# A change to a kernel

A Trainium2 kernel in raw Bass. Each change is traced through the code before it is run; then its result is given, and at the end why.

## The inputs

The reference program's inputs, by name, type and shape:

~~~text
x: float32 [32, 64, 256]
ctx_512: float32 [32, 1601, 64]
L0_xattn_Wq: float32 [256, 256]
L0_xattn_Wkv_expand: float32 [512, 64]
L0_xattn_Wout: float32 [256, 256]
L0_attn_Wq: float32 [256, 2048]
L0_attn_Wk: float32 [256, 512]
L0_attn_Wv: float32 [256, 512]
L0_attn_Wo: float32 [2048, 256]
L0_ffn_norm_w: float32 [256]
L0_ffn_w_gv: float32 [2048, 256]
L0_ffn_w_out: float32 [256, 1024]
~~~

## The kernel

This version passes the check below. Parts that the changes do not touch are left out, as marked.

~~~python
from contextlib import ExitStack
import numpy as np
import concourse.bass as bass
from concourse import mybir
F32 = mybir.dt.float32
F32R = mybir.dt.float32r
BF16 = mybir.dt.bfloat16
F16 = mybir.dt.float16
ALU = mybir.AluOpType
ACT = mybir.ActivationFunctionType
AX = mybir.AxisListType
ADD_ALL = bass.bass_isa.ReduceOp.add
P = 128
BATCH, SQ, D = 32, 64, 256
L = 64
ROWS = BATCH * SQ
TILES = ROWS // P
CT = 4
CHUNKS = TILES // CT
CR = CT * P
CB = CR // SQ
KD = D // P
XH, XD = 16, 16
OCT = 8
HQ = 4
XV = XD + 1
AH, AG, AD = 16, 4, 128
PAIRS = AH // 2
GH = AH // AG
FH = 4 * D
FK = FH // P
HALF = FH // 2
EPS = 1e-5
QB = 127.0
STEP, INV, WORTH = 0, 1, 2
BASE = 1536
ROUND = 1.5 * 2.0 ** 23 + 0x6600
PIECE = 512
U = 4
UNITS = TILES // 2
LATE = 3 * CT // 2 - 2
SLOTS = 3 * CT
def build(nc, x, ctxT, x_wqT, x_wkT, x_wvT, x_woutT, a_wq, a_wk, a_wv, a_wo, f_norm, f_wgvT, f_woutT,
          c_ident, c_causal, c_cosq, c_cosk, out):
    es = ExitStack()
    with es:
        def sb(name, shape, dt=F32):
            return es.enter_context(nc.sbuf_tensor(name, shape, dt))
        def sem(name):
            return es.enter_context(nc.semaphore(name))
        xres = sb("xres", [P, TILES, D])
        ident = sb("ident", [P, P])
        ident_bf = sb("ident_bf", [P, P], BF16)
        ident_h = sb("ident_h", [P, P], F16)
# ... lines 55 to 60 left out
        unround_bias = sb("unround_bias", [P, 1])
# ... lines 62 to 88 left out
        with ExitStack() as p1:
            def sb1(name, shape, dt=F32):
                return p1.enter_context(nc.sbuf_tensor(name, shape, dt))
# ... lines 92 to 103 left out
        with ExitStack() as p2:
            def sb2(name, shape, dt=F32):
                return p2.enter_context(nc.sbuf_tensor(name, shape, dt))
            kT = sb2("kT", [P, AG, CR])
            v_sb = sb2("v_sb", [P, CT, AG * AD])
            oT_hi = sb2("oT_hi", [P, 2, GH, CR], F32R)
            oT_lo = sb2("oT_lo", [P, 2, GH, CR], F32R)
            norm_w = sb2("norm_w", [P, D])
            uT_sb = sb2("uT_sb", [P, SLOTS, D], BF16)
            rowx = sb2("rowx", [P, 3, TILES])
            rowf = sb2("rowf", [P, U, 4])
        with ExitStack() as p3:
            def sb3(name, shape, dt=F32):
                return p3.enter_context(nc.sbuf_tensor(name, shape, dt))
            silu = sb3("silu", [P, 2, HALF])
            hid = sb3("hid", [P, 2, FH])
            hidr = sb3("hidr", [P, 2, FH])
            hidT = sb3("hidT", [P, 2, FH], BF16)
        psum = es.enter_context(nc.psum_tensor("psum", [P, 8, 512], F32))
# ... lines 123 to 209 left out
        p2_x = sem("p2_residual_updated")
# ... lines 211 to 214 left out
        p3_f = sem("p3_factor_steps")
        p3_t = sem("p3_rows_rounded")
        p3_qT = sem("p3_rows_transposed")
        p3_qe = sem("p3_rowsT_in_sbuf")
        p3_gv = sem("p3_gate_value_ready")
        p3_sg = sem("p3_silu_ready")
        p3_h = sem("p3_hidden_ready")
        p3_hm = sem("p3_hidden_max_ready")
        p3_t2 = sem("p3_first_half_rounded")
        p3_t3 = sem("p3_second_half_rounded")
        p3_hT = sem("p3_hidden_transposed")
        p3_he = sem("p3_hiddenT_in_sbuf")
        p3_o = sem("p3_down_ready")
        p3_r = sem("p3_residual_steps")
        p3_y = sem("p3_output_ready")
        qT1 = qT_sb[:, :].rearrange("p (m r) -> p m r", m=KD)
# ... lines 231 to 238 left out
        def bank(i, n=1):
            return psum[:, i:i + n, :].rearrange("p b n -> p (b n)")
        def f32(ap):
            return ap.bitcast(F32)
        w_slices = [wgv[:, 0, :].bitcast(F32)[:, 0:2 * PIECE],
# ... lines 244 to 246 left out
        def has(c, o):
            return not isinstance(c, int) or 0 <= c * CT + o < TILES
        def attended(c, i, first):
            if i < 2:
                return [] if first else [(c - 1, AG - 1, i % 2)]
            return [(c, i // 2 - 1, i % 2)]
        def o_rows(t, g, s, e):
            rows = t[:, g % 2, :, :].rearrange("p h (s t e q) -> p s e t h q", s=2, t=2, e=2)
            return rows[:, s, e, :, :, :]
        def projected(c, i, first):
            if i < 4 and first:
                return [], []
            b, g = (c - 1, AG - 2 + i // 2) if i < 4 else (c, i // 2 - 2)
            h = GH * g + 2 * (i % 2)
            return ([(b, h), (b, h + 1)], []) if i == 3 else ([(b, h)], [(b, h + 1)])
        def centred_at(d):
            return 3 * (d - LATE) - 2
        def rounded_at(d):
            return 3 * (d - LATE)
        def turned_at(d):
            return max(2, 3 * (d - LATE) + 1)
        def unit_banks(d):
            return 2 if d < LATE else 6
        def k_on_p(w):
            return w.rearrange("(k p) n -> p k n", p=P)
        gv_flat = f_wgvT.rearrange("(p k) n -> p (k n)", p=P)
        fo_flat = f_woutT.rearrange("(p k) n -> p (k n)", p=P)
        wq_d, wk_d, wv_d, wo_d, gv_d, fo_d = (k_on_p(w) for w in (a_wq, a_wk, a_wv, a_wo, f_wgvT, f_woutT))
        def cols(dram, sbuf_list, k, n0):
            return dram[:, k, n0:n0 + PIECE], [t[:, k, n0:n0 + PIECE] for t in sbuf_list]
# ... lines 277 to 279 left out
        N_Q_K_V = len(att_pieces)
        att_pieces += [(wo_d[:, h:h + 2, :],
                        [t[:, h:h + 2, :].rearrange("p h n -> p (h n)") for t in (wo_hi, wo_lo)])
                       for h in range(0, AH, 2)]
        mlp_pieces = [(*cols(gv_d, (wgv,), k, n), 0) for k in range(KD) for n in range(0, 2 * FH, PIECE)]
        mlp_pieces += [(fo_d[:, k:k + 2, :], [wdown[:, k:k + 2, :].rearrange("p k n -> p (k n)")], 1)
                       for k in range(0, FK, 2)]
        N_ATT, N_MLP = len(att_pieces), len(mlp_pieces)
        CHUNK_PIECES = N_ATT // CHUNKS
        def low_half(ap):
            return ap.bitcast(F16).rearrange("p (n two) -> p n two", two=2)[:, :, 0]
        def turn_rounded(dst, src):
            return nc.tensor.matmul(dst, low_half(src), ident_h[:, :], start=True, stop=True)
        def transpose(dst, src, idn):
            return nc.tensor.matmul(dst, src, idn, start=True, stop=True, is_transpose=True)
        block = es.enter_context(nc.Block())
        @block.sync
        def _(sp):
            def load_x(c):
                sp.dma_start(xres[:, c * CT:(c + 1) * CT, :],
                             x_d[:, c * CT:(c + 1) * CT, :]).then_inc(s_x[c], 16)
            def load_piece(i):
                if i >= 2:
                    sp.wait_ge(s_pieceused, i - 1)
                dst, src = stage[:, i % 2, :], (att_pieces + mlp_pieces)[i][0]
                if len(src.shape) == 3:
                    dst = dst.rearrange("p (k n) -> p k n", k=src.shape[1])
                sp.dma_start(dst, src).then_inc(s_piece[i % 2], 16)
            def load_ctx(c):
                if c >= 2:
                    sp.wait_ge(p1_v, c - 1)
                for r in range(2):
                    sp.dma_start(ctx_c[r * L:(r + 1) * L, c % 2, :], ctxT[:, c * CR:(c + 1) * CR]).then_inc(s_ctx[c % 2], 16)
            def spread_k(c):
                sp.wait_ge(p1_ke, c + 1)
                if c == 1:
                    sp.wait_ge(s_kzero, 1)
                for half in range(2):
                    bs = slice(half * CB // 2, (half + 1) * CB // 2)
                    for h in range(OCT):
                        rows = slice(h * XD, (h + 1) * XD)
                        sp.dma_start(kbd[rows, c % 2, bs, :, h % HQ, :], kraw[rows, bs, :, :]).then_inc(p1_kbd[half], 16)
            def load_slices(c):
                if c >= 1:
                    sp.wait_ge(s_abs, c * 2)
                for w, flat in zip(w_slices, (gv_flat, fo_flat)):
                    n = w.shape[1]
                    sp.dma_start(w, flat[:, c * n:(c + 1) * n]).then_inc(s_fpiece, 16)
            sp.dma_start(xres[:, 0:2, :], x_d[:, 0:2, :]).then_inc(s_x0, 16)
            sp.dma_start(xwq_raw, k_on_p(x_wqT)).then_inc(s_wq, 16)
            sp.dma_start(xres[:, 2:CT, :], x_d[:, 2:CT, :]).then_inc(s_x[0], 16)
            sp.wait_ge(s_ident, 16)
            for dst, src in ((causal, c_causal), (cosq, c_cosq), (cosk, c_cosk)):
                sp.dma_start(dst[:, :], src).then_inc(s_const, 16)
            for h in range(2):
                for m in range(KD):
# ... lines 336 to 358 left out
            for i in range(N_ATT, N_ATT + N_MLP):
                load_piece(i)
            sp.wait_ge(p1_x, TILES)
            sp.dma_start(norm_w[:, :], f_norm.to_broadcast([P, D])).then_inc(s_norm, 16)
            for it in range(TILES):
                sp.wait_ge(p3_y, it + 1)
                sp.dma_start(out_d[:, bass.ds(it, 1), :], xres[:, bass.ds(it, 1), :]).then_inc(s_out, 16)
            sp.wait_ge(s_out, 16 * TILES)
        @block.gpsimd
        def _(pool):
            nc.gpsimd.memset(on_sb[:, 0, :], 0.0).then_inc(s_spare, 1)
            pool.wait_ge(s_power, 1)
            def inv_root(use, c, ready, n_uses=1):
                pool.wait_ge(s_mv, ready)
                sl = slice(c * CT, (c + 1) * CT)
                nc.gpsimd.tensor_tensor(rstd[:, use:use + n_uses, sl], veps[:, use:use + n_uses, sl],
                                        power[:, 0:n_uses * CT].rearrange("p (u t) -> p u t", u=n_uses),
                                        ALU.pow).then_inc(s_rstd, 1)
            def split(i):
                hi, lo = att_pieces[i][1]
                pool.wait_ge(s_piece[i % 2], 16 * (i // 2 + 1))
                nc.gpsimd.tensor_scalar(hi, stage[:, i % 2, :], 1.0, None, ALU.mult).then_inc(s_psplit, 1)
                pool.wait_ge(s_psplit, i + 1)
                nc.gpsimd.tensor_tensor(lo, stage[:, i % 2, :], f32(hi), ALU.subtract).then_inc(s_pieceused, 1)
            for half, (ready, done) in enumerate(((s_mv0, s_rstd0), (s_mv, s_rstd))):
                pool.wait_ge(ready, 1)
                two = slice(2 * half, 2 * half + 2)
                nc.gpsimd.tensor_tensor(rstd[:, 0, two], veps[:, 0, two], power[:, 0:2], ALU.pow).then_inc(done, 1)
            nc.gpsimd.memset(kbd[:, 1, :, :, :, :], 0.0).then_inc(s_kzero, 1)
            for c in range(CHUNKS):
                for i in range(CHUNK_PIECES):
# ... lines 390 to 392 left out
                    if i == 3 and c == 1:
                        inv_root(1, 0, 4)
            pool.wait_ge(p1_s, TILES)
            inv_root(1, 1, 6)
            pool.wait_ge(s_abs, 2 * CHUNKS)
            nc.gpsimd.partition_all_reduce(wtot[:, :, :].rearrange("p w c -> p (w c)"),
                                           wabs[:, :, :].rearrange("p w c -> p (w c)"),
                                           P, ADD_ALL).then_inc(s_tot, 1)
            pool.wait_ge(s_scale, 1)
            for i, (src, (dst,), which) in enumerate(mlp_pieces):
                n, b = N_ATT + i, (N_ATT + i) % 2
                if i == 2 or i == 4:
                    inv_root(1, 1 + i // 2, 6 + i // 2)
                pool.wait_ge(s_piece[b], 16 * (n // 2 + 1))
                st = stage[:, b, :]
                nc.gpsimd.tensor_scalar(st, st, winv[:, which:which + 1], 1.0,
                                        ALU.mult, ALU.min).then_inc(s_pq, 1)
                pool.wait_ge(s_pq, 2 * i + 1)
                nc.gpsimd.tensor_scalar(st, st, -1.0, ROUND, ALU.max, ALU.add).then_inc(s_pq, 1)
                pool.wait_ge(s_pq, 2 * i + 2)
                nc.gpsimd.tensor_scalar(dst, st, -ROUND, None, ALU.add).then_inc(s_pieceused, 1)
            pool.wait_ge(s_norm, 16)
            def round_half(t):
                pool.wait_ge(p3_f, 3 * t + 2)
                if t >= 2:
                    pool.wait_ge(p3_hT, t - 1)
                nc.gpsimd.tensor_scalar(hidr[:, t % 2, HALF:FH], hid[:, t % 2, HALF:FH],
                                        rowf[:, t % U, INV:INV + 1], ROUND, ALU.mult, ALU.add).then_inc(p3_t3, 1)
            def weigh_rows(t):
                i = t % 2
                pool.wait_ge(p3_n, t + 1)
                nc.gpsimd.tensor_tensor(u_sb[:, i, :], u_sb[:, i, :], norm_w[:, :],
                                        ALU.mult).then_inc(p3_u, 1)
                nc.gpsimd.tensor_scalar(ln_sb[:, i, :], xres[:, t, :], mv[:, t, 0:1], rstd[:, 2, t:t + 1],
                                        ALU.subtract, ALU.mult).then_inc(p3_r, 1)
                pool.wait_ge(p3_r, 2 * t + 1)
                nc.gpsimd.tensor_tensor(xres[:, t, :], xres[:, t, :], ln_sb[:, i, :],
                                        ALU.add).then_inc(p3_r, 1)
            for c in range(CHUNKS - 1):
                inv_root(2, c, 2 * CHUNKS + c + 1, n_uses=2)
                for o in range(CT):
                    weigh_rows(c * CT + o)
            for t in range(TILES):
                round_half(t)
                if t == 3:
                    inv_root(2, CHUNKS - 1, 3 * CHUNKS, n_uses=2)
                for d in (UNITS - 2, UNITS - 1):
                    if t == centred_at(d):
                        weigh_rows(2 * d)
                        weigh_rows(2 * d + 1)
        @block.scalar
        def _(act):
            for r in range(2):
                act.dma_start(ctx_c[r * L:(r + 1) * L, 0, :], ctxT[:, 0:CR]).then_inc(s_ctx[0], 16)
            for r in range(2):
                act.dma_start(xwk[r * L:(r + 1) * L, :], x_wkT).then_inc(s_wk, 16)
            act.dma_start(ident[:, :], c_ident).then_inc(s_ident, 16)
            nc.scalar.preload_act_table(ACT.Exp)
            def k_heads(c, banks, bs, heads):
                for h in heads:
                    last = nc.scalar.activation(
                        kbd[:, c % 2, bs, :, h, :].rearrange("p b m k -> p m b k"),
                        bank(banks, 2).rearrange("p (m b k) -> p m b k", m=KD, b=CB)[:, :, bs, :],
                        ACT.Identity, scale=own[:, h:h + 1])
                return last
            def k_front(c):
                act.wait_ge(p1_k, c + 1)
                if c >= 2:
                    for half in range(2):
                        act.wait_ge(p1_kbd[half], (c - 1) * OCT * 16)
                nc.scalar.copy(kraw[:, :, :, :].rearrange("p b m k -> p m b k"),
                               bank(2, 2).rearrange("p (m b k) -> p m b k", m=KD, b=CB)).then_inc(p1_ke, 1)
# ... lines 465 to 476 left out
            def h_front(c):
                act.wait_ge(p1_hT, c + 1)
                nc.scalar.copy(hT_hi[:, :, :], bank(2, 2)).then_inc(p1_hi, 1)
            def h_front_2(c, banks=0):
                act.wait_ge(p2_hT, c + 1)
                nc.scalar.copy(hT_hi[:, :, :], bank(banks, 2)).then_inc(p2_hi, 1)
            def q_front(c):
                act.wait_ge(p1_q, c + 1)
                nc.scalar.mul(qT_sb[:, :], bank(2, 2), XD ** -0.5).then_inc(p1_qe, 1)
            def evacuate_probs(c, o):
                act.wait_ge(p1_pT, c * CT + o + 1)
                nc.scalar.copy(pT_sb[:, o % 2, :], bank(4, 2)).then_inc(p1_pe, 1)
            def evacuate_oT(c, o):
                act.wait_ge(p1_oT, c * CT + o + 1)
                nc.scalar.copy(xoT[:, :, :], psum[:, 7, D:2 * D]).then_inc(p1_oe, 1)
            def phase_1(c, more):
                for j in range(CT):
# ... lines 494 to 510 left out
            def first_h(half, turned, done):
                rows = slice(half * 2 * P, (half + 1) * 2 * P)
                act.wait_ge(turned, 1)
                nc.scalar.copy(hT_hi[:, :, rows], bank(2 + half).rearrange("p (k r) -> p k r", k=KD)).then_inc(done, 1)
            def first_q(half, projected, done):
                rows = slice(half * 2 * P, (half + 1) * 2 * P)
                act.wait_ge(projected, 1)
                nc.scalar.mul(qT1[:, :, rows], bank(6 + half).rearrange("p (m r) -> p m r", m=KD),
                              XD ** -0.5).then_inc(done, 1)
# ... lines 520 to 539 left out
            def v_front(c, j):
                act.wait_ge(p2_v, c * CT + j + 1)
                nc.scalar.copy(v_sb[:, j, :], bank(j % 2)).then_inc(p2_ve, 1)
            def evacuate_o(c, g, s, e):
                act.wait_ge(p2_o, (c * AG + g) * 2 + s + 1)
                nc.scalar.copy(o_rows(oT_hi, g, s, e),
                               bank(4 + e).rearrange("p (t h q) -> p t h q", t=2, h=GH)).then_inc(p2_oh, 1)
            def sum_slices(c):
                act.wait_ge(s_fpiece, c * 32 + 32)
                for i, w in enumerate(w_slices):
                    nc.scalar.activation(w, w, ACT.Abs, accum_out=wabs[:, i, c:c + 1]).then_inc(s_abs, 1)
            def evacuate_yT(c):
                act.wait_ge(p2_y, c + 1)
                nc.scalar.copy(yT_sb[:, :, :], bank(6, 2)).then_inc(p2_ye, 1)
            def round_unit(d):
                act.wait_ge(p3_rf, 3 * d + 2)
                if d == 0:
                    act.wait_ge(s_pieceused, N_ATT + N_MLP)
                else:
                    act.wait_ge(p3_qT, d)
                for i in range(2):
                    t = 2 * d + i
                    nc.scalar.activation(ur_sb[:, i, :], u_sb[:, i, :], ACT.Identity, bias=round_bias[:, 0:1],
                                         scale=rowx[:, INV, t:t + 1]).then_inc(p3_t, 1)
            def evacuate_unit(d):
                act.wait_ge(p3_qT, d + 1)
                t = 2 * d % SLOTS
                if 2 * d >= SLOTS:
                    act.wait_ge(p3_gv, 2 * (t + 2))
                nc.scalar.activation(uT_sb[:, t:t + 2, :], bank(unit_banks(d)), ACT.Identity,
                                     bias=unround_bias[:, 0:1]).then_inc(p3_qe, 1)
            def gate(t, h):
                act.wait_ge(p3_gv, 2 * t + h + 1)
                if t >= 1:
                    act.wait_ge(p3_h, 2 * t + h - 1)
                nc.scalar.activation(silu[:, h, :], bank(2 * h), ACT.Silu,
                                     scale=rowx[:, WORTH, t:t + 1]).then_inc(p3_sg, 1)
            def round_hidden(t):
                act.wait_ge(p3_f, 3 * t + 2)
                if t >= 2:
                    act.wait_ge(p3_hT, t - 1)
                nc.scalar.activation(hidr[:, t % 2, 0:HALF], hid[:, t % 2, 0:HALF], ACT.Identity,
                                     bias=round_bias[:, 0:1],
                                     scale=rowf[:, t % U, INV:INV + 1]).then_inc(p3_t2, 1)
            def evacuate_hiddenT(t):
                act.wait_ge(p3_hT, t + 1)
                if t >= 2:
                    act.wait_ge(p3_o, t - 1)
                nc.scalar.activation(hidT[:, t % 2, :], bank(4, 2), ACT.Identity,
                                     bias=unround_bias[:, 0:1]).then_inc(p3_he, 1)
            def phase_3(part):
                for j in part:
                    if 1 <= j < TILES:
                        round_hidden(j - 1)
                    if j >= 2:
                        evacuate_hiddenT(j - 2)
                    if j == TILES:
                        round_hidden(j - 1)
                    if j + 1 < TILES:
                        gate(j + 1, 0)
                        gate(j + 1, 1)
                    for d in range(LATE, UNITS):
                        if j == turned_at(d):
                            evacuate_unit(d)
                    for d in range(LATE + 1, UNITS):
                        if j == rounded_at(d):
                            round_unit(d)
# ... lines 607 to 636 left out
                phase_2(it, False, True)
            phase_2(CHUNKS - 1, False, False)
            for j in range(CT):
                evacuate_o(CHUNKS - 1, AG - 1, j // 2, j % 2)
            nc.scalar.preload_act_table(ACT.Silu)
            phase_3([-1, 0])
            round_hidden(0)
            evacuate_yT(CHUNKS - 1)
            gate(2, 0)
            gate(2, 1)
            phase_3(range(2, TILES + 2))
        @block.vector
        def _(dve):
# ... lines 650 to 656 left out
            def chunk_stats(use, first, n):
                tile_stats(first)
                joined_stats(use, first, n)
            def tile_stats(first):
                for j in range(CT):
                    nc.vector.bn_stats(bn[:, j, :], xres[:, first + j, :]).then_inc(s_stat, 1)
            def joined_stats(use, first, n):
                dve.wait_ge(s_stat, n * 2 * CT + CT)
# ... lines 665 to 673 left out
                nc.vector.tensor_scalar(mv[:, bass.ds(first, CT), :], mv_c[:, :, :],
                                        1.0, None, ALU.mult).then_inc(s_mv, 1)
            def normalise(use, it, done):
                for j in range(CT):
                    nc.vector.tensor_scalar(hn[:, j, :], xres[:, it * CT + j, :],
                                            mv[:, it * CT + j, 0:1], rstd[:, use, bass.ds(it * CT + j, 1)],
                                            ALU.subtract, ALU.mult).then_inc(done, 1)
            def per_head(ap, n):
                return ap.unsqueeze(2).to_broadcast([P, ap.shape[1], n])
            def low_half(hi_ready, lo_ready, banks, c):
                dve.wait_ge(hi_ready, c + 1)
                nc.vector.tensor_tensor(hT_lo[:, :, :].rearrange("p k r -> p (k r)"), bank(banks, 2),
                                        f32(hT_hi[:, :, :]).rearrange("p k r -> p (k r)"),
                                        ALU.subtract).then_inc(lo_ready, 1)
            def normalise_o(c, o):
                n, i = c * CT + o, o % 2
                pv = psum[:, 6, 0:XH * XV].rearrange("p (h v) -> p h v", h=XH)
                dve.wait_ge(p1_o, n + 1)
                nc.vector.reciprocal(small[:, 2 + i, :], pv[:, :, XD]).then_inc(p1_rc, 1)
                dve.wait_ge(p1_rc, n + 1)
                nc.vector.tensor_tensor(on_sb[:, i, :].rearrange("p (h v) -> p h v", h=XH),
                                        pv[:, :, 0:XD], per_head(small[:, 2 + i, :], XD),
                                        ALU.mult).then_inc(p1_on, 1)
            def add_cross(c, o):
                n = c * CT + o
                dve.wait_ge(p1_y, n + 1)
                nc.vector.tensor_tensor(xres[:, n, :], xres[:, n, :], psum[:, 7, 0:D],
                                        ALU.add).then_inc(p1_x, 1)
            def new_rows_stats(c, n):
                dve.wait_ge(p1_x, c * CT + CT)
                nc.vector.memset(carrier[:, 1:2], 0.0)
                chunk_stats(1, c * CT, n)
            def per_batch(cos):
                return cos[:, :].unsqueeze(1).to_broadcast([P, CB, SQ])
            def evacuate_k(c, g, banks=0):
                dve.wait_ge(p2_k, c * AG + g + 1)
                nc.vector.tensor_tensor(kT[:, g, :].rearrange("p (b k) -> p b k", b=CB),
                                        bank(banks + g % 2).rearrange("p (b k) -> p b k", b=CB),
                                        per_batch(cosk), ALU.mult).then_inc(p2_ke, 1)
            def evacuate_q(c, h):
                dve.wait_ge(p2_q, c * AH + h + 1)
                nc.vector.tensor_tensor(qT2[:, h % 2, :, :],
                                        bank(h % 2).rearrange("p (b k) -> p b k", b=CB),
                                        per_batch(cosq), ALU.mult).then_inc(p2_qe, 1)
# ... lines 718 to 752 left out
            def first_stats(half, loaded, steps, ready):
# ... lines 754 to 762 left out
                nc.vector.tensor_scalar(veps[:, 0, two], mv_c[:, two, 1], 1.0, EPS, ALU.mult, ALU.add)
                nc.vector.tensor_scalar(mv[:, two, :], mv_c[:, two, :], 1.0, None, ALU.mult).then_inc(ready, 1)
            def first_normalise(half, ready):
                dve.wait_ge(ready, 1)
                for j in (2 * half, 2 * half + 1):
                    nc.vector.tensor_scalar(hn[:, j, :], xres[:, j, :], mv[:, j, 0:1], rstd[:, 0, j:j + 1],
                                            ALU.subtract, ALU.mult).then_inc(p1_hn, 1)
            def first_low(half, hi_ready, lo_ready):
                rows = slice(half * 2 * P, (half + 1) * 2 * P)
                dve.wait_ge(hi_ready, 1)
                nc.vector.tensor_tensor(hT_lo[:, :, rows], bank(2 + half).rearrange("p (k r) -> p k r", k=KD),
                                        f32(hT_hi[:, :, rows]), ALU.subtract).then_inc(lo_ready, 1)
# ... lines 775 to 778 left out
            nc.vector.tensor_reduce(own[:, :], ident[:, :].rearrange("p (m h d) -> p h m d", m=KD, h=HQ),
                                    AX.XY, ALU.add).then_inc(s_own, 1)
            dve.wait_ge(s_wqhi, 1)
            nc.vector.tensor_tensor(xwq_lo[:, :, :], xwq_raw, f32(xwq_hi[:, :, :]),
# ... lines 783 to 798 left out
            def o_low(c, g, s, e):
                dve.wait_ge(p2_oh, (c * AG + g) * CT + 2 * s + e + 1)
                nc.vector.tensor_tensor(o_rows(oT_lo, g, s, e),
                                        bank(4 + e).rearrange("p (t h q) -> p t h q", t=2, h=GH),
                                        f32(o_rows(oT_hi, g, s, e)), ALU.subtract).then_inc(p2_ol, 1)
            def weight_scales():
                dve.wait_ge(s_tot, 1)
                nc.vector.tensor_copy(ident_h[:, :], ident[:, :]).then_inc(s_ident_h, 1)
                nc.vector.tensor_reduce(wmean[:, :], wtot[:, :, :], AX.X, ALU.add).then_inc(s_set_dve, 1)
                dve.wait_ge(s_set_dve, 4)
                for i, n in enumerate((2 * FH * D, FH * D)):
                    last = nc.vector.tensor_scalar(wscale[:, i:i + 1], wmean[:, i:i + 1], 1.0 / n, 1e-5,
                                                   ALU.mult, ALU.max)
                last.then_inc(s_set_dve, 1)
                dve.wait_ge(s_set_dve, 5)
                nc.vector.reciprocal(winv[:, :], wscale[:, :]).then_inc(s_scale, 1)
            def update_residual(c):
                dve.wait_ge(p2_yt, c + 1)
                for j in range(CT):
                    n = c * CT + j
                    nc.vector.tensor_tensor(xres[:, n, :], xres[:, n, :],
                                            psum[:, 6 + j // 2, (j % 2) * D:(j % 2 + 1) * D],
                                            ALU.add).then_inc(p2_x, 1)
            def mlp_stats(c):
                dve.wait_ge(p2_x, c * CT + CT)
                nc.vector.memset(carrier[:, 2:3], 0.0)
                chunk_stats(2, c * CT, c + 2 * CHUNKS)
            def centre_unit(d):
                dve.wait_ge(s_rstd, d * 2 // CT + 2 * CHUNKS + 1)
                if d >= 1:
                    dve.wait_ge(p3_t, 2 * d)
                for i in range(2):
                    t = 2 * d + i
                    nc.vector.tensor_scalar(u_sb[:, i, :], xres[:, t, :], mv[:, t, 0:1],
                                            rstd[:, 3, t:t + 1], ALU.subtract,
                                            ALU.mult).then_inc(p3_n, 1)
            def unit_factors(d):
                two = slice(2 * d, 2 * d + 2)
                for i in range(2):
                    dve.wait_ge(p3_u, 2 * d + i + 1)
                    nc.vector.tensor_reduce(rowx[:, STEP, 2 * d + i:2 * d + i + 1], u_sb[:, i, :],
                                            AX.X, ALU.max, apply_absolute_value=True).then_inc(p3_um, 1)
                dve.wait_ge(p3_um, 2 * d + 2)
                nc.vector.tensor_scalar(rowx[:, STEP, two], rowx[:, STEP, two], 1e-5, 1.0 / QB,
                                        ALU.max, ALU.mult).then_inc(p3_rf, 1)
                dve.wait_ge(p3_rf, 3 * d + 1)
                nc.vector.reciprocal(rowx[:, INV, two], rowx[:, STEP, two]).then_inc(p3_rf, 1)
                nc.vector.tensor_scalar(rowx[:, WORTH, two], rowx[:, STEP, two], wscale[:, 0:1], None,
                                        ALU.mult).then_inc(p3_rf, 1)
            def hidden(t, h):
                dve.wait_ge(p3_sg, 2 * t + h + 1)
                if t >= 2:
                    dve.wait_ge(p3_t2, t - 1)
                    dve.wait_ge(p3_t3, t - 1)
                hs = slice(h * HALF, (h + 1) * HALF)
                nc.vector.scalar_tensor_tensor(hid[:, t % 2, hs], bank(2 * h + 1), rowx[:, WORTH, t:t + 1],
                                               silu[:, h, :], ALU.mult, ALU.mult).then_inc(p3_h, 1)
            def hidden_max(t):
                dve.wait_ge(p3_h, 2 * t + 2)
                nc.vector.tensor_reduce(rowf[:, t % U, STEP:STEP + 1], hid[:, t % 2, :],
                                        AX.X, ALU.max, apply_absolute_value=True).then_inc(p3_hm, 1)
            def hidden_factors(t):
                f = rowf[:, t % U, :]
                dve.wait_ge(p3_hm, t + 1)
                nc.vector.tensor_scalar(f[:, STEP:STEP + 1], f[:, STEP:STEP + 1], 1e-5, 1.0 / QB,
                                        ALU.max, ALU.mult).then_inc(p3_f, 1)
                dve.wait_ge(p3_f, 3 * t + 1)
                nc.vector.reciprocal(f[:, INV:INV + 1], f[:, STEP:STEP + 1]).then_inc(p3_f, 1)
                nc.vector.tensor_scalar(f[:, WORTH:WORTH + 1], f[:, STEP:STEP + 1], wscale[:, 1:2], None,
                                        ALU.mult).then_inc(p3_f, 1)
            def finish(t):
                dve.wait_ge(p3_o, t + 1)
                dve.wait_ge(p3_r, 2 * t + 2)
                dve.wait_ge(p3_f, 3 * t + 3)
                nc.vector.scalar_tensor_tensor(xres[:, t, :], psum[:, 7, 0:D], rowf[:, t % U, WORTH:WORTH + 1],
                                               xres[:, t, :], ALU.mult, ALU.add).then_inc(p3_y, 1)
            def phase_3(part):
                for j in part:
                    if j < TILES:
                        hidden(j, 0)
                        hidden(j, 1)
                        hidden_max(j)
                    if j >= 3:
                        finish(j - 3)
                    if j < TILES:
                        hidden_factors(j)
                    if j == 3:
                        mlp_stats(CHUNKS - 1)
                    for d in range(LATE + 2, UNITS):
                        if j == centred_at(d):
                            centre_unit(d)
                        if j == centred_at(d) + 1:
                            unit_factors(d)
            def phase_2(c, first, more):
                sc = s2_sb.rearrange("p (b k) -> p b k", b=CB)
                ps = bank(3).rearrange("p (b k) -> p b k", b=CB)
                for i in range(PAIRS):
# ... lines 896 to 912 left out
                    dve.wait_ge(p2_e, n + 1)
                    nc.vector.tensor_reduce(small[:, 5, 0:CB], sc, AX.X, ALU.add).then_inc(p2_rs, 1)
                    dve.wait_ge(p2_rs, 2 * n + 1)
                    nc.vector.reciprocal(small[:, 6, 0:CB], small[:, 5, 0:CB]).then_inc(p2_rs, 1)
# ... lines 917 to 969 left out
            for j in range(CT):
                o_low(CHUNKS - 1, AG - 1, j // 2, j % 2)
            phase_3([0])
            unit_factors(LATE + 1)
            phase_3([1])
            update_residual(CHUNKS - 1)
            phase_3(range(2, TILES + 3))
        @block.tensor
        def _(pe):
            def three_passes(dst, w_hi, w_lo, m_hi, m_lo, k, nk=KD):
                nc.tensor.matmul(dst, w_hi, m_hi, start=k == 0, stop=False)
                nc.tensor.matmul(dst, w_lo, m_hi, start=False, stop=False)
                return nc.tensor.matmul(dst, w_hi, m_lo, start=False, stop=k == nk - 1)
            def transpose_rows(c, banks, normalised, done):
                for j in range(CT):
                    pe.wait_ge(normalised, c * CT + j + 1)
                    for k in range(KD):
                        last = transpose(psum[:, banks + k, j * P:(j + 1) * P], hn[:, j, k * P:(k + 1) * P],
                                         ident[:, :])
                last.then_inc(done, 1)
            def k_front(c, banks=2):
                pe.wait_ge(s_ctx[c % 2], (c // 2 + 1) * 16 * 2)
                for m in range(KD):
                    rows = slice(m * L, (m + 1) * L)
                    last = nc.tensor.matmul(bank(banks + m), xwk[rows, m * P:(m + 1) * P], ctx_c[rows, c % 2, :],
                                            start=True, stop=True)
                last.then_inc(p1_k, 1)
            def v_front(c, banks=2):
                w_par = xwv[:, :].rearrange("p (g e v) -> p e g v", e=2, v=XD)
                for q in range(CB // 2):
                    for r in range(2):
                        b, rows = r * (CB // 2) + q, slice(r * L, (r + 1) * L)
                        for e in range(2):
                            last = nc.tensor.matmul(
                                psum[e * SQ:(e + 1) * SQ, banks + r, q * P:(q + 1) * P],
                                ctx_c[rows, c % 2, b * SQ:(b + 1) * SQ], w_par[rows, e, :, :], start=True, stop=True,
                                skip_group_check=True)
                last.then_inc(p1_v, 1)
            def q_front(c):
                pe.wait_ge(p1_lo, c + 1)
                for m in range(KD):
                    ms = slice(m * P, (m + 1) * P)
                    for k in range(KD):
                        last = three_passes(bank(2 + m), xwq_hi[:, k, ms], xwq_lo[:, k, ms],
                                            hT_hi[:, k, :], hT_lo[:, k, :], k)
                last.then_inc(p1_q, 1)
            def transpose_probs(c, o):
                n = c * CT + o
                pe.wait_ge(p1_p, n + 1)
                if has(c, o - 1):
                    pe.wait_ge(p1_pe, n)
                else:
                    pe.wait_ge(p1_ve, 1)
                for g in range(OCT):
                    last = transpose(psum[:, 4 + g // 4, (g % 4) * P:(g % 4 + 1) * P],
                                     sc_sb[:, o % 2, g * P:(g + 1) * P], ident[:, :])
                last.then_inc(p1_pT, 1)
# ... lines 1027 to 1041 left out
            def transpose_o(c, o):
                n = c * CT + o
                pe.wait_ge(p1_on, n + 1)
                if has(c, o - 1):
                    pe.wait_ge(p1_x, n)
                for k in range(KD):
                    last = transpose(psum[:, 7, D + k * P:D + (k + 1) * P],
                                     on_sb[:, o % 2, k * P:(k + 1) * P], ident[:, :])
                last.then_inc(p1_oT, 1)
            def project(c, o):
                pe.wait_ge(p1_oe, c * CT + o + 1)
                if c == 0 and o == 0:
                    pe.wait_ge(s_wout, 16 * KD)
                for k in range(KD):
                    last = nc.tensor.matmul(psum[:, 7, 0:D], xoT[:, k, :], xwout[:, k, :],
                                            start=k == 0, stop=k == KD - 1)
                last.then_inc(p1_y, 1)
# ... lines 1059 to 1070 left out
            def v_front_2(c, j):
                pe.wait_ge(p2_qe, c * AH + j + 3)
                rs = slice(j * P, (j + 1) * P)
                for k in range(KD):
                    last = three_passes(bank(j % 2), hT_hi[:, k, rs], hT_lo[:, k, rs],
                                        wkv_hi[:, 1, k, :], wkv_lo[:, 1, k, :], k)
                last.then_inc(p2_v, 1)
# ... lines 1078 to 1156 left out
            def first_rows(half, done):
                for j in (2 * half, 2 * half + 1):
                    pe.wait_ge(p1_hn, j + 1)
                    for k in range(KD):
                        last = transpose(psum[:, 2 + half, k * 2 * P + (j % 2) * P:k * 2 * P + (j % 2 + 1) * P],
                                         hn[:, j, k * P:(k + 1) * P], ident[:, :])
                last.then_inc(done, 1)
            def first_q(half, ready, done):
                rows = slice(half * 2 * P, (half + 1) * 2 * P)
                pe.wait_ge(ready, 1)
                for m in range(KD):
                    ms = slice(m * P, (m + 1) * P)
                    for k in range(KD):
                        last = three_passes(psum[:, 6 + half, m * 2 * P:(m + 1) * 2 * P], xwq_hi[:, k, ms],
                                            xwq_lo[:, k, ms], hT_hi[:, k, rows], hT_lo[:, k, rows], k)
                last.then_inc(done, 1)
# ... lines 1173 to 1204 left out
            def project_o(c, h):
                g = h // GH
                pe.wait_ge(p2_ol, (c * AG + g) * CT + CT)
                for m in range(KD):
                    ms = slice(m * P, (m + 1) * P)
                    last = three_passes(bank(6 + m), wo_hi[:, h, ms], wo_lo[:, h, ms],
                                        oT_hi[:, g % 2, h % GH, :], oT_lo[:, g % 2, h % GH, :], h, AH)
                if h == AH - 1:
                    last.then_inc(p2_y, 1)
            def transpose_y(c):
                pe.wait_ge(p2_ye, c + 1)
                for j in range(CT):
                    for m in range(KD):
                        last = transpose(psum[:, 6 + j // 2, (j % 2) * D + m * P:(j % 2) * D + (m + 1) * P],
                                         yT_sb[:, m, j * P:(j + 1) * P], ident[:, :])
                last.then_inc(p2_yt, 1)
            def turn_unit(d):
                pe.wait_ge(s_ident_h, 1)
                pe.wait_ge(p3_t, 2 * d + 2)
                if d > LATE:
                    pe.wait_ge(p3_qe, d)
                elif d < LATE:
                    pe.wait_ge(p2_pe, (d // 2 + 2) * PAIRS + 2 * (d % 2))
# ... lines 1228 to 1232 left out
            def gate_value(t, h):
                if h == 0:
                    pe.wait_ge(p3_qe, t // 2 + 1)
                if t >= 1:
                    pe.wait_ge(p3_h, 2 * t + h - 1)
                for b, c0 in ((2 * h, FH), (2 * h + 1, 0)):
                    c0 += h * HALF
                    for k in range(KD):
                        last = nc.tensor.matmul(bank(b), uT_sb[:, t % SLOTS, k * P:(k + 1) * P],
                                                wgv[:, k, c0:c0 + HALF],
                                                start=k == 0, stop=k == KD - 1)
                last.then_inc(p3_gv, 1)
            def transpose_hidden(t):
                pe.wait_ge(p3_t2, t + 1)
                if t >= 1:
                    pe.wait_ge(p3_he, t)
                for k in range(FK):
                    if k == FK // 2:
                        pe.wait_ge(p3_t3, t + 1)
                    last = turn_rounded(psum[:, 4 + k // 4, (k % 4) * P:(k % 4 + 1) * P],
                                        hidr[:, t % 2, k * P:(k + 1) * P])
                last.then_inc(p3_hT, 1)
            def down(t):
                pe.wait_ge(p3_he, t + 1)
                if t >= 1:
                    pe.wait_ge(p3_y, t)
                else:
                    pe.wait_ge(p2_x, TILES)
                for k in range(FK):
                    last = nc.tensor.matmul(psum[:, 7, 0:D], hidT[:, t % 2, k * P:(k + 1) * P],
                                            wdown[:, k, :], start=k == 0, stop=k == FK - 1)
                last.then_inc(p3_o, 1)
            def phase_3(part):
                for j in part:
                    if j + 1 < TILES:
                        gate_value(j + 1, 0)
                        gate_value(j + 1, 1)
                    if j < TILES:
                        transpose_hidden(j - 1)
                    down(j - 2)
                    if j == TILES:
                        transpose_hidden(j - 1)
                    for d in range(LATE, UNITS):
                        if j == turned_at(d):
                            turn_unit(d)
            def phase_2(c, first, more):
                for i in range(PAIRS):
# ... lines 1280 to 1295 left out
                    if i == 4 and not first:
                        pe.wait_ge(p2_x, c * CT)
                    for b, h in early:
                        project_o(b, h)
# ... lines 1300 to 1327 left out
                    if i == 0 and c >= 2:
                        pe.wait_ge(p3_qe, 2 * c - 3)
                    if i == 2 and c >= 2:
                        pe.wait_ge(p3_qe, 2 * c - 2)
                    for j in range(CT):
                        last = transpose(psum[:, 2, j * P:(j + 1) * P],
# ... lines 1334 to 1378 left out
def _constants():
    f32 = np.float32
    keys, parts = np.arange(SQ), np.arange(P)
    causal = np.where(keys[None, :] <= (parts % SQ)[:, None], 0.0, -(2.0 - 2.0 ** -7) * 2.0 ** 127).astype(f32)
    inv = (f32(1.0) / f32(10000.0) ** (np.arange(0, AD, 2, dtype=f32) / f32(AD))).astype(f32)
    freqs = keys.astype(f32)[None, :] * np.concatenate([inv, inv])[:, None]
    cos = np.cos(freqs).astype(f32)
    return {"c_ident": np.eye(P, dtype=f32), "c_causal": causal, "c_cosq": cos,
            "c_cosk": (cos * f32(2.0 * AD ** -0.5)).astype(f32)}
def kernel(x, ctx_512, L0_xattn_Wq, L0_xattn_Wkv_expand, L0_xattn_Wout, L0_attn_Wq, L0_attn_Wk, L0_attn_Wv,
# ... lines 1389 to 1410 left out
    args = [nc.dram_tensor(k, v.shape, F32, kind="ExternalInput").ap() for k, v in arrays.items()]
    out = nc.dram_tensor("out", (ROWS, D), F32, kind="ExternalOutput").ap()
# ... lines 1413 to 1416 left out
~~~

## The check

Each version is built for the chip and then run in the instruction-level simulator with its race detector on. The run must end, and the outputs must be finite and agree with the reference within bounds. A version can fail by a data race, a semaphore race, a deadlock, NaN or inf, wrong values, a read of memory that it has not written, or a refusal by the build. The simulator fills memory that was never written with NaN and refuses most reads of bytes that still belong to an earlier tile.

## Change 1, to the kernel above

~~~diff
--- before.py
+++ after.py
@@ -39,6 +39,7 @@
 U = 4
 UNITS = TILES // 2
 LATE = 3 * CT // 2 - 2
+LAST = TILES - 1
 SLOTS = 3 * CT
 def build(nc, x, ctxT, x_wqT, x_wkT, x_wvT, x_woutT, a_wq, a_wk, a_wv, a_wo, f_norm, f_wgvT, f_woutT,
           c_ident, c_causal, c_cosq, c_cosk, out):
@@ -112,6 +113,7 @@
             uT_sb = sb2("uT_sb", [P, SLOTS, D], BF16)
             rowx = sb2("rowx", [P, 3, TILES])
             rowf = sb2("rowf", [P, U, 4])
+            ys = sb2("ys", [P, 2, D])
         with ExitStack() as p3:
             def sb3(name, shape, dt=F32):
                 return p3.enter_context(nc.sbuf_tensor(name, shape, dt))
@@ -220,8 +222,10 @@
         p3_sg = sem("p3_silu_ready")
         p3_h = sem("p3_hidden_ready")
         p3_hm = sem("p3_hidden_max_ready")
-        p3_t2 = sem("p3_first_half_rounded")
-        p3_t3 = sem("p3_second_half_rounded")
+        p3_t2 = sem("p3_half_rounded_by_scalar")
+        p3_t3 = sem("p3_halves_rounded_by_pool")
+        p3_he2 = sem("p3_half_of_hiddenT_by_vector")
+        p3_ys = sem("p3_output_scaled")
         p3_hT = sem("p3_hidden_transposed")
         p3_he = sem("p3_hiddenT_in_sbuf")
         p3_o = sem("p3_down_ready")
@@ -265,6 +269,8 @@
             return 3 * (d - LATE)
         def turned_at(d):
             return max(2, 3 * (d - LATE) + 1)
+        def out_bank(t):
+            return psum[:, 6 if t % 2 and t > CT else 7, 0:D]
         def unit_banks(d):
             return 2 if d < LATE else 6
         def k_on_p(w):
@@ -286,10 +292,10 @@
                        for k in range(0, FK, 2)]
         N_ATT, N_MLP = len(att_pieces), len(mlp_pieces)
         CHUNK_PIECES = N_ATT // CHUNKS
-        def low_half(ap):
+        def low_bits(ap):
             return ap.bitcast(F16).rearrange("p (n two) -> p n two", two=2)[:, :, 0]
         def turn_rounded(dst, src):
-            return nc.tensor.matmul(dst, low_half(src), ident_h[:, :], start=True, stop=True)
+            return nc.tensor.matmul(dst, low_bits(src), ident_h[:, :], start=True, stop=True)
         def transpose(dst, src, idn):
             return nc.tensor.matmul(dst, src, idn, start=True, stop=True, is_transpose=True)
         block = es.enter_context(nc.Block())
@@ -412,12 +418,17 @@
                 pool.wait_ge(s_pq, 2 * i + 2)
                 nc.gpsimd.tensor_scalar(dst, st, -ROUND, None, ALU.add).then_inc(s_pieceused, 1)
             pool.wait_ge(s_norm, 16)
-            def round_half(t):
+            def round_half(t, h):
                 pool.wait_ge(p3_f, 3 * t + 2)
                 if t >= 2:
                     pool.wait_ge(p3_hT, t - 1)
-                nc.gpsimd.tensor_scalar(hidr[:, t % 2, HALF:FH], hid[:, t % 2, HALF:FH],
+                hs = slice(h * HALF, (h + 1) * HALF)
+                nc.gpsimd.tensor_scalar(hidr[:, t % 2, hs], hid[:, t % 2, hs],
                                         rowf[:, t % U, INV:INV + 1], ROUND, ALU.mult, ALU.add).then_inc(p3_t3, 1)
+            def add_rows(t):
+                pool.wait_ge(p3_r, 2 * t + 2)
+                pool.wait_ge(p3_ys, t + 1)
+                nc.gpsimd.tensor_tensor(xres[:, t, :], xres[:, t, :], ys[:, t % 2, :], ALU.add).then_inc(p3_y, 1)
             def weigh_rows(t):
                 i = t % 2
                 pool.wait_ge(p3_n, t + 1)
@@ -433,13 +444,18 @@
                 for o in range(CT):
                     weigh_rows(c * CT + o)
             for t in range(TILES):
-                round_half(t)
+                if t < LAST:
+                    round_half(t, 0)
+                round_half(t, 1)
+                if t >= 2:
+                    add_rows(t - 2)
                 if t == 3:
                     inv_root(2, CHUNKS - 1, 3 * CHUNKS, n_uses=2)
                 for d in (UNITS - 2, UNITS - 1):
                     if t == centred_at(d):
                         weigh_rows(2 * d)
                         weigh_rows(2 * d + 1)
+            add_rows(LAST - 1)
         @block.scalar
         def _(act):
             for r in range(2):
@@ -574,10 +590,10 @@
                     act.wait_ge(p3_h, 2 * t + h - 1)
                 nc.scalar.activation(silu[:, h, :], bank(2 * h), ACT.Silu,
                                      scale=rowx[:, WORTH, t:t + 1]).then_inc(p3_sg, 1)
-            def round_hidden(t):
+            def round_hidden():
+                t = LAST
                 act.wait_ge(p3_f, 3 * t + 2)
-                if t >= 2:
-                    act.wait_ge(p3_hT, t - 1)
+                act.wait_ge(p3_hT, t - 1)
                 nc.scalar.activation(hidr[:, t % 2, 0:HALF], hid[:, t % 2, 0:HALF], ACT.Identity,
                                      bias=round_bias[:, 0:1],
                                      scale=rowf[:, t % U, INV:INV + 1]).then_inc(p3_t2, 1)
@@ -585,16 +601,29 @@
                 act.wait_ge(p3_hT, t + 1)
                 if t >= 2:
                     act.wait_ge(p3_o, t - 1)
-                nc.scalar.activation(hidT[:, t % 2, :], bank(4, 2), ACT.Identity,
-                                     bias=unround_bias[:, 0:1]).then_inc(p3_he, 1)
+                if t < LAST:
+                    nc.scalar.activation(hidT[:, t % 2, :], bank(4, 2), ACT.Identity,
+                                         bias=unround_bias[:, 0:1]).then_inc(p3_he, 1)
+                else:
+                    nc.scalar.activation(hidT[:, t % 2, 0:HALF], bank(4), ACT.Identity,
+                                         bias=unround_bias[:, 0:1]).then_inc(p3_he, 1)
+            def scale_output(t):
+                act.wait_ge(p3_o, t + 1)
+                act.wait_ge(p3_f, 3 * t + 3)
+                if t >= 2:
+                    act.wait_ge(p3_y, t - 1)
+                nc.scalar.activation(ys[:, t % 2, :], out_bank(t), ACT.Copy,
+                                     scale=rowf[:, t % U, WORTH:WORTH + 1]).then_inc(p3_ys, 1)
             def phase_3(part):
                 for j in part:
-                    if 1 <= j < TILES:
-                        round_hidden(j - 1)
-                    if j >= 2:
+                    if 2 <= j < TILES + 1:
                         evacuate_hiddenT(j - 2)
                     if j == TILES:
-                        round_hidden(j - 1)
+                        round_hidden()
+                    if j >= 3:
+                        scale_output(j - 3)
+                    if j == TILES + 1:
+                        evacuate_hiddenT(j - 2)
                     if j + 1 < TILES:
                         gate(j + 1, 0)
                         gate(j + 1, 1)
@@ -640,7 +669,6 @@
                 evacuate_o(CHUNKS - 1, AG - 1, j // 2, j % 2)
             nc.scalar.preload_act_table(ACT.Silu)
             phase_3([-1, 0])
-            round_hidden(0)
             evacuate_yT(CHUNKS - 1)
             gate(2, 0)
             gate(2, 1)
@@ -848,8 +876,7 @@
             def hidden(t, h):
                 dve.wait_ge(p3_sg, 2 * t + h + 1)
                 if t >= 2:
-                    dve.wait_ge(p3_t2, t - 1)
-                    dve.wait_ge(p3_t3, t - 1)
+                    dve.wait_ge(p3_t3, 2 * (t - 1))
                 hs = slice(h * HALF, (h + 1) * HALF)
                 nc.vector.scalar_tensor_tensor(hid[:, t % 2, hs], bank(2 * h + 1), rowx[:, WORTH, t:t + 1],
                                                silu[:, h, :], ALU.mult, ALU.mult).then_inc(p3_h, 1)
@@ -866,11 +893,17 @@
                 nc.vector.reciprocal(f[:, INV:INV + 1], f[:, STEP:STEP + 1]).then_inc(p3_f, 1)
                 nc.vector.tensor_scalar(f[:, WORTH:WORTH + 1], f[:, STEP:STEP + 1], wscale[:, 1:2], None,
                                         ALU.mult).then_inc(p3_f, 1)
+            def evacuate_last():
+                dve.wait_ge(p3_hT, LAST + 2)
+                dve.wait_ge(p3_o, LAST - 1)
+                nc.vector.tensor_scalar(hidT[:, LAST % 2, HALF:FH], bank(5), -float(BASE), None,
+                                        ALU.add).then_inc(p3_he2, 1)
             def finish(t):
                 dve.wait_ge(p3_o, t + 1)
                 dve.wait_ge(p3_r, 2 * t + 2)
                 dve.wait_ge(p3_f, 3 * t + 3)
-                nc.vector.scalar_tensor_tensor(xres[:, t, :], psum[:, 7, 0:D], rowf[:, t % U, WORTH:WORTH + 1],
+                dve.wait_ge(p3_y, t)
+                nc.vector.scalar_tensor_tensor(xres[:, t, :], out_bank(t), rowf[:, t % U, WORTH:WORTH + 1],
                                                xres[:, t, :], ALU.mult, ALU.add).then_inc(p3_y, 1)
             def phase_3(part):
                 for j in part:
@@ -878,8 +911,6 @@
                         hidden(j, 0)
                         hidden(j, 1)
                         hidden_max(j)
-                    if j >= 3:
-                        finish(j - 3)
                     if j < TILES:
                         hidden_factors(j)
                     if j == 3:
@@ -973,7 +1004,9 @@
             unit_factors(LATE + 1)
             phase_3([1])
             update_residual(CHUNKS - 1)
-            phase_3(range(2, TILES + 3))
+            phase_3(range(2, TILES))
+            evacuate_last()
+            finish(LAST)
         @block.tensor
         def _(pe):
             def three_passes(dst, w_hi, w_lo, m_hi, m_lo, k, nk=KD):
@@ -1243,23 +1276,32 @@
                                                 start=k == 0, stop=k == KD - 1)
                 last.then_inc(p3_gv, 1)
             def transpose_hidden(t):
-                pe.wait_ge(p3_t2, t + 1)
                 if t >= 1:
                     pe.wait_ge(p3_he, t)
                 for k in range(FK):
-                    if k == FK // 2:
-                        pe.wait_ge(p3_t3, t + 1)
+                    if t == LAST and k == 0:
+                        pe.wait_ge(p3_t2, 1)
+                    elif t == LAST and k == FK // 2:
+                        pe.wait_ge(p3_t3, 2 * t + 1)
+                    elif k % (FK // 2) == 0:
+                        pe.wait_ge(p3_t3, 2 * t + 1 + k // (FK // 2))
                     last = turn_rounded(psum[:, 4 + k // 4, (k % 4) * P:(k % 4 + 1) * P],
                                         hidr[:, t % 2, k * P:(k + 1) * P])
-                last.then_inc(p3_hT, 1)
+                    if k == FK - 1 or t == LAST and k == FK // 2 - 1:
+                        last.then_inc(p3_hT, 1)
             def down(t):
                 pe.wait_ge(p3_he, t + 1)
-                if t >= 1:
-                    pe.wait_ge(p3_y, t)
+                if t == 0:
+                    pe.wait_ge(p2_x, TILES)
+                elif t <= CT:
+                    pe.wait_ge(p3_ys, t)
                 else:
-                    pe.wait_ge(p2_x, TILES)
+                    pe.wait_ge(p3_qe, UNITS)
+                    pe.wait_ge(p3_ys, t - 1)
                 for k in range(FK):
-                    last = nc.tensor.matmul(psum[:, 7, 0:D], hidT[:, t % 2, k * P:(k + 1) * P],
+                    if t == LAST and k == FK // 2:
+                        pe.wait_ge(p3_he2, 1)
+                    last = nc.tensor.matmul(out_bank(t), hidT[:, t % 2, k * P:(k + 1) * P],
                                             wdown[:, k, :], start=k == 0, stop=k == FK - 1)
                 last.then_inc(p3_o, 1)
             def phase_3(part):
~~~

### Trace

1. The diff in order, with TILES = 16, CT = 4, UNITS = 8, LATE = 4, U = 4.
 - `LAST = 15` is new.
 - `ys` [128, 2, 256] F32 joins the p2 buffers, 2 KiB per partition.
 - `p3_t2` and `p3_t3` are renamed as strings only; `p3_he2` and `p3_ys` are new.
 - `out_bank(t)` gives bank 6 for odd t above 4, otherwise bank 7.
 - `low_half` on `ap` becomes `low_bits`.
 - Pool: `round_half(t, h)` on `hidr`/`hid`, `add_rows(t)` on `xres`/`ys` with `p3_y`, and a new loop.
 - Scalar: `round_hidden` for tile 15 only, a half-width last `evacuate_hiddenT`, `scale_output`, and the removed `round_hidden(0)`.
 - Vector: `hidden` waits on `p3_t3` only; `evacuate_last` is added; `finish` runs for tile 15 only.
 - Tensor: `transpose_hidden` has new waits and a split `p3_hT`; `down` has new waits and `out_bank`.

2. Space. `ys` adds 2 KiB. The full total cannot be formed, since many allocations are left out. The p3 buffers take 4096 + 8192 + 8192 + 4096 = 24576 bytes. The p2 buffers start with `kT` 8192, `v_sb` 8192 and `oT_hi` 16384 bytes. If p3 reuses the start of p2's range, it ends inside `oT_hi`, well short of `ys` at the end of p2.

3. Operands. `ys` is SBUF, written by ScalarE from PSUM and read by Pool from SBUF. Pool touches no PSUM in `add_rows` or `round_half`, so the Trainium skill's PSUM page rule on GpSimd is kept. `evacuate_last` reads bank 5 on VectorE and writes BF16 to SBUF; the narrow-write warning concerns PSUM destinations only. The immediate `-1536.0` matches `BASE`.

4. Rounding counts. Pool increments `p3_t3` twice per tile for t = 0..14, then once for 15.
 - Tile 0: `transpose_hidden(0)` waits for 1 at k = 0 and 2 at k = 4.
 - Tile 7: it waits for 15 and 16; Pool has made 14 before tile 7. These agree.
 - Tile 15: Pool makes number 31; the wait `2 * t + 1` is 31. The first half waits `p3_t2 >= 1`, the only increment of that semaphore. These agree.
 - `hidden(t)` waits `2 * (t - 1)`, which is both halves of tile t - 2. The old content of `hid[:, t % 2]` has been read. For t = 15 this is 28, tiles 0..13. This closes.

5. Does dropping `finish(j - 3)` from VectorE leave `rowf` slot t % 4 overwritten too early? `hidden_factors(t)` rewrites WORTH, last read by `scale_output(t - 4)`. On ScalarE that call comes at j = t - 1, before `gate(t, 0)` in the same j. `hidden(t, 0)` waits `p3_sg >= 2t + 1`, from that gate. The Trainium skill's tensor engine page states that ACT is strict FIFO, so the earlier access is behind the gate. `INV` of tile t - 4 is covered by the `p3_t3` wait in step 4.

6. `ys` slots. `scale_output(t)` waits `p3_y >= t - 1` for t >= 2, which is `add_rows(t - 2)`, the last reader of that slot. `add_rows(t)` waits `p3_ys >= t + 1`. Its `xres` update follows `weigh_rows(t)` through `p3_r >= 2t + 2`. Closed.

7. Bank 7 for early tiles. `down(1)` waits `p3_ys >= 1`, so tile 0 has been read; `down(4)` waits for 4. Tile 0 waits `p2_x >= 16`, as before. Closed.

8. Bank 6 is also where units d >= 4 are turned (`unit_banks(d)` is 6). `down` guards this for t > 4 with `pe.wait_ge(p3_qe, UNITS)`, a wait for 8. Can 8 be reached when `down(5)` is issued?
 - `p3_qe` rises once per `evacuate_unit(d)`, after `act.wait_ge(p3_qT, d + 1)`.
 - `turned_at(d)` is `max(2, 3 * (d - LATE) + 1)`: unit 4 at j = 2, unit 5 at 4, unit 6 at 7, unit 7 at 10.
 - The tensor loop in each j runs the gates, `transpose_hidden(j - 1)`, `down(j - 2)`, then `turn_unit(d)` if `j == turned_at(d)`.
 - `down(5)` belongs to j = 7. At that point units 0..5 have been turned, so `p3_qe` can be at most 6.
 - `turn_unit(6)` stands after `down(5)` in the same j, and `turn_unit(7)` three trips later. Both are behind the wait on the same in-order queue.

9. Could omitted lines supply the two missing increments? `turn_unit` and the tensor engine's top-level calls are partly left out, so the other engines serve as the test.
 - `rounded_at(7)` is 9, so `round_unit(7)` is in ScalarE's j = 9, inside the printed `phase_3(range(2, TILES + 2))`.
 - ScalarE at j = 8 calls `scale_output(5)`, which waits `p3_o >= 6`, made by `down(5)` itself. ScalarE therefore cannot reach j = 9 either.
 - Its `evacuate_unit(7)` is at j = 10, also behind.
 - The original consumer confirms the scale of the count: `gate_value` waits `t // 2 + 1`, one per unit, so the value 8 belongs to unit 7.

10. The cycle at trip 7 is: the tensor queue at `down(5)` needs `p3_qe` = 8. That needs `evacuate_unit(7)` on ScalarE, behind `scale_output(5)`, which needs `p3_o` = 6 from `down(5)`. No timing changes this.

11. Is anything broken before j = 7? At trip 4, `centre_unit(6)` waits `s_rstd >= 6 * 2 // 4 + 9 = 12`. Pool's `inv_root` at t = 3 follows `add_rows(1)`, which needs `p3_ys` = 2 from ScalarE's j = 4, which needs `down(1)` at tensor j = 3. That `down` uses the `t <= CT` branch and passes. Unit 6's `weigh_rows` at t = 4 follows `add_rows(2)`, fed by `down(2)` at j = 4. Both advance.

12. The tail: `p3_hT` gets 15 + 2 = 17, and `evacuate_last` waits `LAST + 2` = 17. `evacuate_hiddenT(15)` waits 16, the first half. `finish(15)` waits `p3_y >= 15`. These are consistent, but never reached.

13. Forecast: the pipeline works through tiles 0 to 4. Tensor then stops at `down(5)` on `pe.wait_ge(p3_qe, UNITS)`, with the semaphore at 6 at most. This is certain on every schedule, and no earlier race appears in the printed lines. The expected failure is a deadlock.

Verdict before the run: it deadlocks (chance of passing: 3 in 100).

### Result

The version deadlocked.

~~~text
DeadlockException: Deadlock detected!
simulate(): machine quiescent with 17 timeline(s) still parked — deadlock:
  core 0 I-1244: parked on SemWait { wait: SyncWait { sync_type: semaphore, id: 200, ant_name: Some("p3_rows_transposed"), wait_mode: sem_ge_imm, wait_value: Some(7), wait_reg: None }, receive_overhead_ns: 4 }
  core 0 I-214: parked on SemWait { wait: SyncWait { sync_type: semaphore, id: 214, ant_name: Some("p3_output_ready"), wait_mode: sem_ge_imm, wait_value: Some(6), wait_reg: None }, receive_overhead_ns: 0 }
  core 0 I-2636: parked on SemWait { wait: SyncWait { sync_type: semaphore, id: 195, ant_name: Some("p3_rows_weighted"), wait_mode: sem_ge_imm, wait_value: Some(15), wait_reg: None }, receive_overhead_ns: 7 }
  core 0 I-555: parked on SemWait { wait: SyncWait { sync_type: semaphore, id: 209, ant_name: Some("p3_output_scaled"), wait_mode: sem_ge_imm, wait_value: Some(6), wait_reg: None }, receive_overhead_ns: 35 }
[cut]
~~~

## Trying a fix

Step 8 found it. Unit 6's evacuation awaits p3_rows_transposed 7, stopping ScalarE before step 10's `scale_output(5)`. Tile 5 lacks p3_output_scaled 6 and p3_output_ready 6; unit 7 lacks p3_rows_weighted 15. The rest is cut. Bank 6 must start after `turn_unit(7)`: tile 9.

~~~diff
--- before.py
+++ after.py
@@ -271,5 +271,5 @@
             return max(2, 3 * (d - LATE) + 1)
         def out_bank(t):
-            return psum[:, 6 if t % 2 and t > CT else 7, 0:D]
+            return psum[:, 6 if t % 2 and t > 2 * CT else 7, 0:D]
         def unit_banks(d):
             return 2 if d < LATE else 6
@@ -1294,5 +1294,5 @@
                 if t == 0:
                     pe.wait_ge(p2_x, TILES)
-                elif t <= CT:
+                elif t <= 2 * CT:
                     pe.wait_ge(p3_ys, t)
                 else:
~~~

Tiles 1 to 8 now stay in bank 7 and wait for `p3_ys` = t. `turn_unit(7)` is issued at trip 10, before `down(9)` at trip 11, and ScalarE evacuates unit 7 at its trip 10, so 8 is reachable. Tile 10 needs `p3_ys` = 9, which covers tile 8 in bank 7. The remaining risk is the split tail for tile 15, which the deadlock hid; its printed counts agree, so passing is likely. Chance of passing: 88 in 100.

The patched version passed the check.

The pass confirms that unit 7 is evacuated before `down(9)` needs it and that the tail for tile 15 holds; the patched version was not run on a chip. The patch cures the fault. It gives up the second bank for tiles 5 and 7. "Bank 6 must start after `turn_unit(7)`" is too strong: tile 7 could use it if `down(7)` waited only for `p3_qe` = 7 and `turn_unit(7)` also waited for `p3_ys` = 8.

## Why change 1 failed

A wait must not stand, on one in-order queue, ahead of a call that its own count needs. Here `down(5)` waits for `p3_qe` = 8, and `turn_unit(6)` and `turn_unit(7)`, which that count needs, are issued after it on the tensor queue. Before the change every `down` wrote bank 7, and those after tile 0 waited, besides their own `p3_he`, only for the previous tile's output, so bank 6 stayed with the units. A chip would also hang (not run), since the semaphore cannot reach 8.

The trace in hindsight. Steps 8 to 10 decided it, and they hold. Step 9 names a later ScalarE stop than the real one: `evacuate_unit(6)` in j = 7 parks before `scale_output(5)` in j = 8. The result settles the doubt over left-out tensor lines, as `p3_rows_transposed` stayed below 7. It also bears out step 13: the output loop waiting for 6 shows that tiles 0 to 4 finished and tile 5 did not. The count of one increment per unit for units 0 to 3 rests partly on left-out lines. The failing run did not reach the tail in step 12; the patched version did, and passed. No second fault showed.

To carry over. When a software-pipelined loop gains a wait for a count, compute the trip at which the waiting call is issued and the trip that issues, on the same queue, the last call that the count needs, directly or through another engine; that call must come first, within a trip as well. When the threshold moves, move the bank choice that it guards with it.
